# A change to a kernel

A Trainium2 kernel in raw Bass. Each change is traced through the code before it is run; then its result is given, and at the end why.

## The inputs

From the reference program:

~~~python
kernel_name = 'mk_gnn_preln_d2_gnn_r64_388e84'
~~~

The reference program's inputs, by name, type and shape:

~~~text
x: float32 [50000, 256]
src: int32 [12500]
dst: int32 [12500]
edge_attr_64: float32 [12500, 64]
edge_weight: float32 [12500]
L0_gnn_ln_g: float32 [256]
L0_gnn_ln_b: float32 [256]
L0_gnn_Wq: float32 [256, 256]
L0_gnn_bq: float32 [256]
L0_gnn_Wk: float32 [256, 256]
L0_gnn_bk: float32 [256]
L0_gnn_Wv: float32 [256, 256]
L0_gnn_bv: float32 [256]
L0_gnn_Wo: float32 [256, 256]
L0_gnn_bo: float32 [256]
L0_gnn_Wdk: float32 [256, 64]
L0_gnn_bdk: float32 [256]
L0_gnn_Wdv: float32 [256, 64]
L0_gnn_bdv: float32 [256]
L1_gnn_W: float32 [256, 256]
L1_gnn_b: float32 [256]
L1_gnn_W1: float32 [256, 256]
L1_gnn_b1: float32 [256]
L1_gnn_W2: float32 [256, 256]
L1_gnn_b2: float32 [256]
~~~

## The kernel

This version passes the check below. Parts that the changes do not touch are left out, as marked.

~~~python
from contextlib import ExitStack
import concourse.bass as bass
from concourse import mybir
P = 128
D = 256
R = 64
N = 50000
E = 12500
KC = D // P
EC = -(-E // P)
ET = E - (EC - 1) * P
G = 4
GN = G * P
NG = -(-N // GN)
GT = (N - (NG - 1) * GN) // G
COLS = NG * G
ROWS = NG * GN
assert ROWS - N >= P
MESSAGE_STEPS = 11
PAIR_STEPS = 5
NODE_STEPS = 9
EP = EC // 2
FILLS_FIRST = 60
FILLS_STEP = 5
CUTOFF = 5.0
EPS = 1e-5
PI = 3.14159265358979
F32 = mybir.dt.float32
BF16 = mybir.dt.bfloat16
F16 = mybir.dt.float16
I32 = mybir.dt.int32
ALU = mybir.AluOpType
ACT = mybir.ActivationFunctionType
class Step:
    def __init__(self, off, reg=None, unroll=1):
        self.off, self.reg, self.unroll = off, reg, unroll
    def back(self, n):
        return Step(self.off - n, self.reg, self.unroll)
    def within(self, count):
        return self.reg is not None or 0 <= self.off < count
    def past(self, n):
        return self.reg is not None or self.off >= n
    def value(self, add=0, times=1):
        if self.reg is None:
            return (self.off + add) * times
        return self.reg * (self.unroll * times) + (self.off + add) * times
    def slot(self, ring):
        return self.off % ring
    def pair(self):
        return self.off // 2 % 2
    def turns(self, ring, times=16, add=1):
        if self.reg is None:
            return times * (self.off // ring + add)
        return self.reg * (times * (self.unroll // ring)) + times * (self.off // ring + add)
def run_steps(eng, count, depth, unroll, warm, body):
    first = -(-(depth + warm) // unroll)
    last = (count - 1) // unroll
    for s in range(first * unroll):
        body(Step(s))
    with eng.Fori(first, last) as reg:
        for u in range(unroll):
            body(Step(u, reg, unroll))
    for s in range(last * unroll, count + depth):
        body(Step(s))
def build(nc, x, src, dst, edge_attr, edge_weight, ln_g, ln_b, Wq, bq, Wk, bk, Wv, bv, Wo, bo,
          Wdk, bdk, Wdv, bdv, W, b, W1, b1, W2, b2, out):
    ctx = ExitStack()
    with ctx:
        def sb(name, shape, dt=F32):
            return ctx.enter_context(nc.sbuf_tensor(name, shape, dt))
        def ring(name, n, shape, dt=F32):
            return [sb(f"{name}{i}", shape, dt) for i in range(n)]
        def sem(name):
            return ctx.enter_context(nc.semaphore(name))
        def sems(name, n):
            return [sem(f"{name}_{i}") for i in range(n)]
        sums0 = nc.dram_tensor("sums0_dram", (ROWS, D), F32).ap()
        sums1 = nc.dram_tensor("sums1_dram", (ROWS, D), F32).ap()
        table = nc.dram_tensor("table_dram", (P * COLS, 1), F32).ap()
        bank = ctx.enter_context(nc.psum_tensor("bank", [P, 8, 512], F32))
        identity = sb("identity", [P, P])
        before = sb("before", [P, 2 * P])
# ... lines 83 to 107 left out
        def temp(shape, dt=F32):
            return place(early, shape, dt)
# ... lines 110 to 164 left out
        s_fill, s_fill1, s_table = sem("s_fill"), sem("s_fill1"), sem("s_table")
        s_hot, s_hotw, s_hotmm, s_pass = sem("s_hot"), sem("s_hotw"), sem("s_hotmm"), sem("s_pass")
        s_fillrow, s_tab_sb, s_cos, s_zero = sem("s_fillrow"), sem("s_tab_sb"), sem("s_cos"), sem("s_zero")
        s_deg, s_rsq = sem("s_deg"), sem("s_rsq")
        s_endsf, s_turned, s_ready = sem("s_endsf"), sem("s_turned"), sem("s_ready")
        CG = ring("cg_", 3, [P, G, 2 * D])
        fill_b, fill_0 = CG[0][:, 0:2, :], CG[0][:, 2:4, :]
# ... lines 172 to 177 left out
        st = ring("st_", 2, [P, 4, 6])
        mv = ring("mv_", 2, [P, 4, 2])
        ve = ring("ve_", 2, [P, 4, 1])
        rs = ring("rs_", 2, [P, 4, 1])
        nb = ring("nb_", 2, [P, 4, 1])
        zT = ring("zT_", 2, [P, 2 * KC, P])
        aT = ring("aT_", 2, [R + 1, P])
        DS = ring("ds_", 2, [P, 2 * D])
        KD = ring("kd_", 2, [P, D])
# ... lines 187 to 191 left out
        EQ = ring("eq_", 2, [P, P])
        MSG = ring("msg_", 2, [P, D])
        ST = ring("stt_", 2, [P, KC, P])
        UB4 = sb("ub4", [P, 4, D])
        UB = [UB4[:, i, :] for i in range(4)]
# ... lines 197 to 207 left out
        def halved(t, i):
            return t[:, 2 * i:2 * i + 2, :].rearrange("p a d -> p (a d)").rearrange("p (a d) -> p a d", a=4)
# ... lines 210 to 213 left out
        EN = ring("en_", 2, [P, 2, 2 * P])
# ... lines 215 to 219 left out
        n_ic, n_row, n_c0, n_sc = sem("n_ic"), sems("n_row", 2), sems("n_c0", 2), sem("n_sc")
        (n_x1, n_st, n_mv, n_ve, n_rs, n_nb, n_h, n_eq, n_cnt, n_en, n_fst, n_idx, n_U, n_UB) = [
            sem("n_" + n) for n in "x1 st mv ve rs nb h eq cnt en fst idx U UB".split()]
        def part(width):
            return place(late, [P, width])
        X = [part(G * D) for _ in range(4)]
        X1 = [part(G * D) for _ in range(8)]
        H = [part(G * D) for _ in range(2)]
        H1 = [part(G * D) for _ in range(2)]
        AG = [part(G * D) for _ in range(2)]
        hT = [part(KC * GN) for _ in range(2)]
        rT = [part(KC * GN) for _ in range(2)]
        rooms = [t[:, 2 * i:2 * i + 2, :].rearrange("p a d -> p (a d)") for t in CG for i in range(2)]
        S0 = rooms[2:6]
        S1 = rooms[0:2] + [part(G * D) for _ in range(2)]
        b_st = ring("b_st_", 2, [P, 2 * G, 6])
        b_mv = ring("b_mv_", 2, [P, 2 * G, 2])
        b_ve, b_rs, b_nb = (ring(f"b_{n}_", 2, [P, 2 * G, 1]) for n in ("ve", "rs", "nb"))
        g_x, g_s0, g_s1, g_out = sems("g_x", 4), sems("g_s0", 4), sems("g_s1", 4), sems("g_out", 8)
        (g_st, g_mv, g_ve, g_rs, g_rsd, g_nb, g_h, g_xh, g_x1, g_h1, g_ag, g_T, g_hT, g_m1, g_rT, g_m2, g_fin) = [
            sem("g_" + n) for n in "st mv ve rs rsd nb h xh x1 h1 ag T hT m1 rT m2 fin".split()]
        s_end2 = sem("s_end2")
        def pass_on(eng, *waits):
            for s, v in waits:
                eng.wait_ge(s, v)
            if not all(isinstance(v, int) for _, v in waits):
                eng.sem_inc(s_pass)
        block = ctx.enter_context(nc.Block())
        @block.sync
        def _(sp):
            sp.wait_ge(s_zero, 1)
            full = (EC - 1) * P
            for i, t in enumerate((src, dst, edge_weight)):
                to = e_rows[:, i, :] if t.dtype == F32 else e_rows[:, i, :].bitcast(I32)
                sp.dma_start(to[0:EC - 1, :], t[0:full].rearrange("(c p) -> c p", p=P)).then_inc(s_rows, 16)
                sp.dma_start(to[EC - 1:EC, 0:ET], t[full:E].rearrange("(c p) -> c p", c=1)).then_inc(s_rows, 16)
            for i, w in enumerate((Wq, Wk, Wv, Wo, W)):
                sp.dma_start(w_raw[:, i, :, :], w.rearrange("(c p) k -> p c k", p=P)).then_inc(s_ldw, 16)
            for i, w in enumerate((Wdk, Wdv)):
                sp.dma_start(wd_raw[:, i, :, :], w.rearrange("(c p) k -> p c k", p=P)).then_inc(s_ldw, 16)
            sp.dma_start(w1_raw[:, :, :], W1.rearrange("(c p) k -> p c k", p=P)).then_inc(s_ldw, 16)
            sp.dma_start(w2_sb[:, :, :], W2.rearrange("(c p) k -> p c k", p=P)).then_inc(s_ldw, 16)
            with nc.allow_non_contiguous_dma(reason="256 numbers, one a partition"):
                for t, v in ((g_col, ln_g), (b_col, ln_b), (b0_col, b), (b1_col, b1)):
                    sp.dma_start(t[:, :], v.rearrange("(c p) -> p c", p=P)).then_inc(s_ldw, 16)
            for i, v in enumerate((bq, bk, bv, b2)):
                sp.dma_start(rows3[:, i * D:(i + 1) * D],
                             v.rearrange("(a d) -> a d", a=1).broadcast_to([3, D])).then_inc(s_ldw, 16)
            for i, v in enumerate((bdk, bdv)):
                sp.dma_start(wd_t[R:R + 1, i * D:(i + 1) * D], v.rearrange("(a d) -> a d", a=1)).then_inc(s_ldw, 16)
            sp.wait_ge(s_zero, 2)
            rows_b = fill_b.rearrange("p a d -> p (a d)")
            rows_0 = fill_0.rearrange("p a d -> p (a d)")
            for r in range(G):
                sp.dma_start(rows_b[:, r * D:(r + 1) * D],
                             bo.rearrange("(a d) -> a d", a=1).broadcast_to([P, D])).then_inc(s_fillrow, 16)
            def group(t, k, parts=P):
                return t[bass.ds(k.value(0, GN), parts * G), :].rearrange("(p j) d -> p (j d)", j=G)
            sp.wait_ge(s_fillrow, 16 * G)
            for i in range(FILLS_FIRST):
                sp.dma_start(group(sums0, Step(i)), rows_b).then_inc(s_fill, 16)
            sp.wait_ge(s_tab_sb, 1)
            sp.dma_start(table.rearrange("(p c) k -> p (c k)", p=P), dinv[:, :]).then_inc(s_table, 16)
            def load_edges(s):
                k = s
                if k.within(EC):
                    n = k.off if k.reg is None else None
                    rows = ET if n == EC - 1 else P
                    if k.past(4):
                        pass_on(sp, (m_T, k.value(-3)))
                    sp.dma_start(attr[k.slot(4)][0:rows, :],
                                 edge_attr[bass.ds(k.value(0, P), rows), :]).then_inc(m_attr[k.slot(4)], 16)
                    if k.past(4):
                        pass_on(sp, (m_eq, k.value(-3)))
                    sp.dma_start(row_d[k.slot(4)][:, 0:rows],
                                 dst[bass.ds(k.value(0, P), rows)].rearrange("(a e) -> a e", a=1)
                                 .broadcast_to([P, rows])).then_inc(m_row[k.slot(4)], 16)
                    sp.dma_start(group(sums1, k), rows_0).then_inc(s_fill1, 16)
                    if k.reg is None:
                        at0 = FILLS_FIRST + FILLS_STEP * k.off
                        for i in range(at0, min(at0 + FILLS_STEP, NG)):
                            sp.dma_start(group(sums0, Step(i)), rows_b).then_inc(s_fill, 16)
            assert NG == EC and NG - FILLS_FIRST <= 8 * FILLS_STEP
            run_steps(sp, EC, 0, 4, 8, load_edges)
            def load_src(s):
                k = s
                if k.within(EP):
                    rows = E - (EP - 1) * 2 * P if k.reg is None and k.off == EP - 1 else 2 * P
                    if k.past(2):
                        pass_on(sp, (n_eq, k.value(-1)))
                    sp.dma_start(row_s[k.slot(2)][:, 0:rows],
                                 src[bass.ds(k.value(0, 2 * P), rows)].rearrange("(a e) -> a e", a=1)
                                 .broadcast_to([P, rows])).then_inc(n_row[k.slot(2)], 16)
            run_steps(sp, EP, 0, 4, 4, load_src)
            sp.wait_ge(s_end2, 1)
            STORE = NODE_STEPS + 1
            def nodes(s):
                k = s
                if k.within(NG):
                    parts = GT if k.reg is None and k.off == NG - 1 else P
                    if k.past(4):
                        pass_on(sp, (g_xh, k.value(-3)))
                    sp.dma_start(X[k.slot(4)][0:parts, :],
                                 group(x, k, parts)).then_inc(g_x[k.slot(4)], 16)
                    if not k.past(1):
                        sp.wait_ge(n_idx, EP)
                        sp.wait_ge(n_U, EP)
                    if k.past(4):
                        pass_on(sp, (g_x1, k.value(-3)))
                    sp.dma_start(S0[k.slot(4)][0:parts, :], group(sums0, k, parts)).then_inc(g_s0[k.slot(4)], 16)
                k = s.back(2)
                if k.within(NG):
                    parts = GT if k.reg is None and k.off == NG - 1 else P
                    if not k.past(1):
                        sp.wait_ge(n_sc, 32 * EP)
                    if k.past(4):
                        pass_on(sp, (g_ag, k.value(-3)))
                    sp.dma_start(S1[k.slot(4)][0:parts, :], group(sums1, k, parts)).then_inc(g_s1[k.slot(4)], 16)
                k = s.back(STORE)
                if k.within(NG):
                    parts = GT if k.reg is None and k.off == NG - 1 else P
                    pass_on(sp, (g_fin, k.value(1)))
                    sp.dma_start(group(out, k, parts), X1[k.slot(8)][0:parts, :]).then_inc(g_out[k.slot(8)], 16)
            run_steps(sp, NG, STORE + 1, 8, 4, nodes)
            for q in range(8):
                sp.wait_ge(g_out[q], 16 * ((NG - q + 7) // 8))
        @block.gpsimd
        def _(pool):
            c = [0]
            def link(ins):
                c[0] += 1
                ins.then_inc(s_const, 1)
                pool.wait_ge(s_const, c[0])
            link(pool.memset(ones[:, :], 1.0))
            link(pool.memset(before[:, 0:P], 1.0))
            link(pool.affine_select(out=identity[:, :], in_=ones[:, :], compare_op=ALU.is_equal, fill=0.0,
                                    base=0, pattern=[[-1, P]], channel_multiplier=1))
# ... lines 357 to 364 left out
            last_entry = pool.to_reg(P * COLS - 1)
            def inv_sqrt(var, to, ready, done, k):
                width = var.shape[1]
                pool.wait_ge(ready, k.value(1))
                pool.tensor_tensor(to, var, minus_half[:, 0:width].rearrange("p (a b) -> p a b", b=1),
                                   ALU.pow).then_inc(done, 1)
            def scatter_add(sums, idx, rows, done):
                pool.indirect_dma_start(sums, bass.IndirectOffsetOnAxis(idx, 0), rows, None,
                                        bounds_check=last_row, compute_op=ALU.add).then_inc(done, 16)
            def gather(to, table, idx, bound, done):
                pool.indirect_dma_start(to, None, table, bass.IndirectOffsetOnAxis(idx, 0), bounds_check=bound,
                                        oob_is_err=True).then_inc(done, 16)
            def messages(s):
# ... lines 378 to 393 left out
                if k.within(EC):
                    if not k.past(1):
                        pool.wait_ge(s_table, 16)
                    gather(tab_d[pair][:, half, :], table, ib[pair][:, half, 2:3], last_entry, m_tab[pair])
                k = s.back(11)
# ... lines 399 to 406 left out
            run_steps(pool, EC, MESSAGE_STEPS, 4, 4, messages)
            pool.wait_ge(m_sc, 16 * EC)
            def messages2(s):
                k = s
# ... lines 411 to 421 left out
                k = s.back(5)
                if k.within(EP):
                    w = [(n_UB, k.value(1)), (n_idx, k.value(1))]
                    if k.past(1):
                        w.append((n_sc, k.value(0, 32)))
                    else:
                        w.append((s_fill1, 16 * NG))
                    pass_on(pool, *w)
                    for i in range(2):
                        scatter_add(sums1, sidx2[k.slot(4)][:, i:i + 1], UB[2 * k.slot(2) + i], n_sc)
            run_steps(pool, EP, PAIR_STEPS, 4, 4, messages2)
            def nodes(s):
                k = s
                if k.within(NG + 2):
                    inv_sqrt(b_ve[k.slot(2)][:, :, :], b_rs[k.slot(2)][:, :, :], g_ve, g_rs, k)
            run_steps(pool, NG, NODE_STEPS, 8, 4, nodes)
        @block.vector
        def _(dve):
            c = [0]
            def link(ins):
                c[0] += 1
                ins.then_inc(s_dve, 1)
                dve.wait_ge(s_dve, c[0])
            dve.memset(e_rows[:, :, :], 0.0).then_inc(s_zero, 1)
            dve.memset(fill_0, 0.0).then_inc(s_zero, 1)
            link(dve.memset(half_pi[:, :], PI / 2))
            link(dve.memset(ones3[:, :], 1.0))
# ... lines 449 to 490 left out
            link(dve.tensor_scalar(cut[:, :], away[:, :], PI / CUTOFF, None, ALU.mult))
            dve.tensor_scalar(cut[:, :], cut[:, :], PI, None, ALU.min).then_inc(s_cos, 1)
            dve.wait_ge(s_cos, 2)
            link(dve.tensor_scalar(cut[:, :], cut[:, :], 0.5, 0.5, ALU.mult, ALU.add))
# ... lines 495 to 497 left out
            def col(t, k, i=None):
                if i is not None:
                    return t[:, bass.ds(k.value(0), 1), i]
                at0 = t[:, bass.ds(k.value(0), 1)]
                return at0 if len(t.shape) == 2 else at0.rearrange("p a b -> p (a b)")
            def hot(s):
                k = s
                q = k.slot(4)
                if k.past(4):
                    dve.wait_ge(s_hotmm, k.value(-3))
                dve.tensor_scalar(hot_p[q][:, 0, :], iota_p[:, :], col(pkey, k, 1), None, ALU.is_equal)
                dve.tensor_copy(ew_now[q][:, :], ew_part[:, bass.ds(k.value(0), 1), :]
                                .rearrange("p a b -> p (a b)")).then_inc(s_hot, 1)
                dve.tensor_scalar(hot_c[q][:, :], iota_c[:, :], col(ckey, k, 1), None, ALU.is_equal)
                dve.tensor_scalar(hot_p[q][:, 1, :], iota_p[:, :], col(pkey, k, 1), col(ew_part, k, 0),
                                  ALU.is_equal, ALU.mult).then_inc(s_hot, 1)
# ... lines 514 to 541 left out
            def pair_of(t, k, *i):
                return t[(slice(None), bass.ds(k.value(0), 2), *i)]
            def indices(k):
                dve.tensor_copy(ib[k.pair()][:, :, :], pair_of(look, k, slice(None))).then_inc(m_ib, 1)
            def messages(s):
                a, h, t, m, f = s.back(1), s.back(3), s.back(5), s.back(7), s.back(9)
                u, q, v = s.back(1), m.slot(2), s.back(2)
                if v.within(EC + 2):
                    dve.wait_ge(m_rs, v.value(1))
                    dve.scalar_tensor_tensor(nb[v.slot(2)][:, :, :], mv[v.slot(2)][:, :, 0:1], -1.0,
                                             rs[v.slot(2)][:, :, :], ALU.mult, ALU.mult).then_inc(m_nb, 1)
                if m.within(EC):
                    dve.wait_ge(m_qkv, m.value(1))
                    dve.wait_ge(m_ds, m.value(1))
                    dve.tensor_tensor(KD[q][:, :], bank[:, 2 + q, 0:D], DS[q][:, 0:D], ALU.mult).then_inc(m_kd, 1)
                if a.within(EC):
                    dve.wait_ge(m_x[a.slot(4)], a.turns(4, 32))
                    for i in range(2):
                        ins = dve.bn_stats(st[u.slot(2)][:, i, :], X2[a.slot(4)][:, i, :])
# ... lines 561 to 570 left out
                if m.within(EC):
                    dve.wait_ge(m_row[m.slot(4)], m.turns(4))
                    if m.past(2):
                        dve.wait_ge(m_S, m.value(-1))
                    dve.tensor_scalar(EQ[q][:, :], row_d[m.slot(4)][:, :], col(dst_f, m), None,
                                      ALU.is_equal).then_inc(m_eq, 1)
                if u.within(EC + 2):
                    pass_on(dve, (m_st, u.value(1)))
                    for i in [0, 1] * a.within(EC) + [2, 3] * h.within(EC):
                        ins = dve.bn_aggr(mv[u.slot(2)][:, i, :], st[u.slot(2)][:, i, :])
                    ins.then_inc(m_mv, 1)
                if f.within(EC):
                    dve.wait_ge(m_S, f.value(1))
                    dve.tensor_copy(ST[f.slot(2)][:, :, :].rearrange("p k e -> p (k e)"),
                                    bank[:, 5, 0:KC * P]).then_inc(m_ST, 1)
                if u.within(EC + 2):
                    dve.wait_ge(m_mv, u.value(1))
                    dve.tensor_scalar(ve[u.slot(2)][:, :, :], mv[u.slot(2)][:, :, 1:2], EPS, None,
                                      ALU.add).then_inc(m_ve, 1)
# ... lines 590 to 609 left out
                if last:
                    dve.wait_ge(m_fst, f.turns(2, 1))
                    if f.past(4):
                        dve.wait_ge(m_sc, f.value(-3, 16))
                    dve.tensor_scalar(sidx[z][:, :], fst[z][:, :], dump_f[:, 0:1], None, ALU.add).then_inc(m_idx, 1)
                if a.within(EC) and a.slot(2) == 1:
                    dve.wait_ge(m_tab[a.pair()], a.turns(4, 32))
                    dve.tensor_tensor(pair_of(norm, a.back(1)), tab_d[a.pair()][:, :, 0],
                                      pair_of(ew_f, a.back(1)), ALU.mult).then_inc(m_keep, 1)
# ... lines 619 to 623 left out
            def cols(t, k, *i):
                return t[(slice(None), bass.ds(k.value(0, 2), 2), *i)]
            def ends(k):
                dve.tensor_copy(ic[k.slot(2)][:, :], cols(look, k, 0)).then_inc(n_ic, 1)
            ends(Step(0))
            def messages2(s):
                v = s.back(2)
                z = v.slot(2)
                if v.within(EP):
                    dve.wait_ge(n_rs, v.value(1))
                    dve.scalar_tensor_tensor(nb[z][:, 0:2, :], mv[z][:, 0:2, 0:1], -1.0,
                                             rs[z][:, 0:2, :], ALU.mult, ALU.mult).then_inc(n_nb, 1)
                a = s.back(1)
                q = a.slot(2)
                if a.within(EP):
                    dve.wait_ge(n_c0[q], a.turns(2, 32))
                    if a.past(2):
                        dve.wait_ge(n_h, a.value(-1))
                    dve.tensor_tensor(X1e[q], cols(kept, a, slice(None)), C0[q], ALU.add).then_inc(n_x1, 1)
                    dve.wait_ge(n_row[q], a.turns(2))
                    for i in range(2):
                        ins = dve.tensor_scalar(EQ2[q][:, i, :], row_s[q][:, :],
# ... lines 646 to 660 left out
                    dve.wait_ge(n_mv, a.value(1))
                    dve.tensor_scalar(ve[q][:, 0:2, :], mv[q][:, 0:2, 1:2], EPS, None, ALU.add).then_inc(n_ve, 1)
                    if a.past(2):
                        dve.wait_ge(n_U, a.value(-1))
                    for i in range(2):
                        ins = dve.tensor_scalar(EN[q][:, i, :], EQ2[q][:, i, :],
# ... lines 667 to 672 left out
                if k.within(EP):
# ... lines 674 to 676 left out
                    dve.tensor_scalar(sidx2[k.slot(4)][:, :], fst2[k.slot(4)][:, :], dump_f[:, 0:1], None,
                                      ALU.add).then_inc(n_idx, 1)
                k = s.back(-1)
                if k.within(EP):
                    if k.past(2):
                        pass_on(dve, (n_c0[k.slot(2)], k.back(2).turns(2, 32)))
                    ends(k)
            run_steps(dve, EP, PAIR_STEPS, 4, 4, messages2)
            dve.wait_ge(n_x1, EP)
            dve.sem_inc(s_end2)
            for i in range(2):
                link(dve.memset(b_mv[i][:, :, :], 0.0))
            def nodes(s):
                a, v, h = s, s.back(1), s.back(2)
                z = v.slot(2)
                if v.within(NG + 2):
                    r = s.back(3)
                    dve.wait_ge(g_rs, v.value(1))
                    if r.within(NG):
                        dve.tensor_tensor(b_rs[z][:, G:2 * G, 0], b_rs[z][:, G:2 * G, 0],
                                          dinv2[:, bass.ds(r.value(0, G), G)], ALU.mult).then_inc(g_rsd, 1)
                        dve.wait_ge(g_rsd, r.value(1))
                    dve.scalar_tensor_tensor(b_nb[z][:, :, :], b_mv[z][:, :, 0:1], -1.0, b_rs[z][:, :, :],
                                             ALU.mult, ALU.mult).then_inc(g_nb, 1)
                if h.within(NG):
                    dve.wait_ge(g_h, h.value(1))
                    if h.past(8):
                        dve.wait_ge(g_out[h.slot(8)], h.back(8).turns(8))
                    dve.tensor_tensor(X1[h.slot(8)], X[h.slot(4)], H[h.slot(2)], ALU.add).then_inc(g_xh, 1)
                if a.within(NG):
                    dve.wait_ge(g_x[a.slot(4)], a.turns(4))
                    for j in range(G):
                        ins = dve.bn_stats(b_st[a.slot(2)][:, j, :], X[a.slot(4)][:, j * D:(j + 1) * D])
                if h.within(NG):
                    dve.wait_ge(g_xh, h.value(1))
                    dve.wait_ge(g_s0[h.slot(4)], h.turns(4))
                    dve.tensor_tensor(X1[h.slot(8)], X1[h.slot(8)], S0[h.slot(4)], ALU.add).then_inc(g_x1, 1)
                    dve.wait_ge(g_x1, h.value(1))
                    for j in range(G):
                        ins = dve.bn_stats(b_st[a.slot(2)][:, G + j, :], X1[h.slot(8)][:, j * D:(j + 1) * D])
                if a.within(NG + 2):
                    ins.then_inc(g_st, 1)
                    pass_on(dve, (g_st, a.value(1)))
                    for j in list(range(G)) * a.within(NG) + list(range(G, 2 * G)) * h.within(NG):
                        ins = dve.bn_aggr(b_mv[a.slot(2)][:, j, :], b_st[a.slot(2)][:, j, :])
                    ins.then_inc(g_mv, 1)
                    dve.wait_ge(g_mv, a.value(1))
                    dve.tensor_scalar(b_ve[a.slot(2)][:, :, :], b_mv[a.slot(2)][:, :, 1:2], EPS, None,
                                      ALU.add).then_inc(g_ve, 1)
                k = s.back(4)
                if k.within(NG):
                    dve.wait_ge(g_h1, k.value(1))
                    if k.past(2):
                        dve.wait_ge(g_T, k.value(-1))
                    dve.wait_ge(g_s1[k.slot(4)], k.turns(4))
                    for j in range(G):
                        at0 = slice(j * D, (j + 1) * D)
                        ins = dve.scalar_tensor_tensor(AG[k.slot(2)][:, at0], S1[k.slot(4)][:, at0],
                                                       dinv[:, bass.ds(k.value(0, G) + j, 1)],
                                                       H1[k.slot(2)][:, at0], ALU.mult, ALU.add)
                    ins.then_inc(g_ag, 1)
                k = s.back(8)
                if k.within(NG):
                    dve.wait_ge(g_m2, k.value(1))
                    to = 4 + 2 * k.slot(2)
                    dve.tensor_tensor(X1[k.slot(8)], X1[k.slot(8)],
                                      bank[:, to:to + 2, :].rearrange("p a b -> p (a b)"), ALU.add).then_inc(g_fin, 1)
            run_steps(dve, NG, NODE_STEPS, 8, 4, nodes)
        @block.scalar
        def _(act):
            act.wait_ge(s_cos, 1)
            act.wait_ge(s_dve, 1)
            act.activation(cut[:, :], cut[:, :], ACT.Sin, bias=half_pi[:, 0:1], scale=-1.0).then_inc(s_cos, 1)
            for i in range(3):
                act.wait_ge(s_pre_pe, 2 + i)
# ... lines 752 to 761 left out
            def hot(s):
                q = s.slot(4)
                act.wait_ge(s_hot, s.value(0, 2) + 1)
                if s.past(4):
                    act.wait_ge(s_hotmm, s.value(-3))
                for i in (1, 2):
                    ins = act.activation(hot_p[q][:, 1 + i, :], hot_p[q][:, 0, :], ACT.Copy,
                                         scale=ew_now[q][:, i:i + 1])
                ins.then_inc(s_hotw, 1)
# ... lines 771 to 818 left out
            def messages2(s):
                k = s.back(4)
                q = k.slot(2)
                if k.within(EP):
                    act.wait_ge(n_U, k.value(1))
                    if k.past(2):
                        act.wait_ge(n_sc, k.value(-1, 32))
# ... lines 826 to 828 left out
                q = k.slot(2)
                if k.within(EP):
                    act.wait_ge(n_nb, k.value(1))
                    if k.past(2):
                        act.wait_ge(n_U, k.value(-1))
                    for i in range(2):
                        ins = act.activation(H1e[q][:, i, :], X1e[q][:, i, :], ACT.Relu, bias=nb[q][:, i, :],
                                             scale=rs[q][:, i, :])
                    ins.then_inc(n_h, 1)
            run_steps(act, EP, PAIR_STEPS, 4, 4, messages2)
            def nodes(s):
                k = s.back(5)
                if k.within(NG):
                    act.wait_ge(g_T, k.value(1))
                    if k.past(2):
                        act.wait_ge(g_m1, k.value(-1))
                    for c in range(KC):
                        ins = act.activation(hT[k.slot(2)][:, c * GN:(c + 1) * GN], bank[:, c, :], ACT.Copy)
                    ins.then_inc(g_hT, 1)
                k = s.back(3)
                if k.within(NG):
                    act.wait_ge(g_nb, k.value(3))
                    if k.past(2):
                        act.wait_ge(g_ag, k.value(-1))
                    for j in range(G):
                        ins = act.activation(H1[k.slot(2)][:, j * D:(j + 1) * D], X1[k.slot(8)][:, j * D:(j + 1) * D],
                                             ACT.Relu, bias=b_nb[k.slot(2)][:, G + j, :],
                                             scale=b_rs[k.slot(2)][:, G + j, :])
                    ins.then_inc(g_h1, 1)
                k = s.back(1)
                if k.within(NG):
                    act.wait_ge(g_nb, k.value(1))
                    if k.past(2):
                        act.wait_ge(g_xh, k.value(-1))
                    for j in range(G):
                        ins = act.activation(H[k.slot(2)][:, j * D:(j + 1) * D], X[k.slot(4)][:, j * D:(j + 1) * D],
                                             ACT.Relu, bias=b_nb[k.slot(2)][:, j, :], scale=b_rs[k.slot(2)][:, j, :])
                    ins.then_inc(g_h, 1)
                k = s.back(6)
                if k.within(NG):
                    act.wait_ge(g_m1, k.value(1))
                    if k.past(2):
                        act.wait_ge(g_m2, k.value(-1))
                    for c in range(KC):
                        ins = act.activation(rT[k.slot(2)][:, c * GN:(c + 1) * GN], bank[:, 2 + c, :], ACT.Relu,
                                             bias=b01_col[:, c:c + 1])
                    ins.then_inc(g_rT, 1)
            run_steps(act, NG, NODE_STEPS, 8, 4, nodes)
        @block.tensor
        def _(pe):
# ... lines 879 to 885 left out
            pe.wait_ge(s_ldw, 16 * 19)
            def turned(to, w):
                for k in range(KC):
                    for o in range(KC):
                        ins = pe.transpose(bank[:, to, k * D + o * P:k * D + (o + 1) * P],
                                           w[:, o, k * P:(k + 1) * P], identity[:, :])
                ins.then_inc(s_pre_pe, 1)
# ... lines 893 to 901 left out
            def hot(s):
                k = s
                q = k.slot(4)
                first, last = k.reg is None and k.off == 0, k.reg is None and k.off == EC - 1
                for i in range(3):
                    pe.wait_ge(*((s_hot, k.value(1, 2)) if i == 0 else (s_hotw, k.value(1))))
                    ins = pe.matmul(bank[:, 2, 0:COLS], hot_p[q][:, 1 + i, :], hot_c[q][:, :],
                                    start=first and i == 0, stop=last and i == 2)
                ins.then_inc(s_hotmm, 1)
# ... lines 911 to 928 left out
            def messages(s):
                k = s.back(5)
                if k.within(EC):
                    pe.wait_ge(m_z, k.value(1))
                    pe.wait_ge(m_attr[k.slot(4)], k.turns(4))
                    if k.past(1):
                        pe.wait_ge(m_zT, k.value(0))
# ... lines 936 to 982 left out
            def messages2(s):
                k = s.back(3)
                q = k.slot(2)
                if k.within(EP):
                    pe.wait_ge(n_en, k.value(1))
                    pe.wait_ge(n_h, k.value(1))
                    if k.past(2):
                        pe.wait_ge(n_UB, k.value(-1))
                    for to in range(2):
                        for i in range(2):
                            ins = pe.matmul(bank[:, q, to * D:(to + 1) * D], EN[q][:, i, to * P:(to + 1) * P],
                                            H1e[q][:, i, :], start=(i == 0), stop=(i == 1))
                    ins.then_inc(n_U, 1)
            run_steps(pe, EP, PAIR_STEPS, 4, 4, messages2)
            def nodes(s):
                k = s.back(5)
                if k.within(NG):
                    pe.wait_ge(g_ag, k.value(1))
                    if k.past(1):
                        pe.wait_ge(g_hT, k.value(0))
                    for c in range(KC):
                        for j in range(G):
                            ins = pe.transpose(bank[:, c, j * P:(j + 1) * P],
                                               AG[k.slot(2)][:, j * D + c * P:j * D + (c + 1) * P], identity[:, :])
                    ins.then_inc(g_T, 1)
                k = s.back(6)
                if k.within(NG):
                    pe.wait_ge(g_hT, k.value(1))
                    if k.past(1):
                        pe.wait_ge(g_rT, k.value(0))
                    for m in range(KC):
                        for c in range(KC):
                            ins = pe.matmul(bank[:, 2 + m, :], w01[:, c, m * P:(m + 1) * P],
                                            hT[k.slot(2)][:, c * GN:(c + 1) * GN], start=(c == 0),
                                            stop=(c == KC - 1))
                    ins.then_inc(g_m1, 1)
                k = s.back(7)
                if k.within(NG):
                    pe.wait_ge(g_rT, k.value(1))
                    if k.past(2):
                        pe.wait_ge(g_fin, k.value(-1))
                    for j in range(G):
                        to = bank[:, 4 + 2 * k.slot(2) + j // 2, (j % 2) * D:(j % 2 + 1) * D]
                        pe.matmul(to, ones3[:, :], bias3[:, 3 * D:], start=True, stop=False)
                        for c in range(KC):
                            ins = pe.matmul(to, rT[k.slot(2)][:, c * GN + j * P:c * GN + (j + 1) * P], w2_sb[:, c, :],
                                            start=False, stop=(c == KC - 1))
                    ins.then_inc(g_m2, 1)
            run_steps(pe, NG, NODE_STEPS, 8, 4, nodes)
_INS = ['x', 'src', 'dst', 'edge_attr_64', 'edge_weight', 'L0_gnn_ln_g', 'L0_gnn_ln_b', 'L0_gnn_Wq', 'L0_gnn_bq',
        'L0_gnn_Wk', 'L0_gnn_bk', 'L0_gnn_Wv', 'L0_gnn_bv', 'L0_gnn_Wo', 'L0_gnn_bo', 'L0_gnn_Wdk', 'L0_gnn_bdk',
        'L0_gnn_Wdv', 'L0_gnn_bdv', 'L1_gnn_W', 'L1_gnn_b', 'L1_gnn_W1', 'L1_gnn_b1', 'L1_gnn_W2', 'L1_gnn_b2']
def kernel(**inputs):
# ... lines 1036 to 1040 left out
    for name in _INS:
        a = np.ascontiguousarray(inputs[name])
        arrays[f"in_{name}_dram"] = a
        args.append(nc.dram_tensor(f"in_{name}_dram", a.shape, mybir.dt.from_np(a.dtype), kind="ExternalInput").ap())
    args.append(nc.dram_tensor("out_0_dram", (N, D), F32, kind="ExternalOutput").ap())
# ... lines 1046 to 1049 left out
~~~

## The check

Each version is built for the chip and then run in the instruction-level simulator with its race detector on. The run must end, and the outputs must be finite and agree with the reference within bounds. A version can fail by a data race, a semaphore race, a deadlock, NaN or inf, wrong values, a read of memory that it has not written, or a refusal by the build. The simulator fills memory that was never written with NaN and refuses most reads of bytes that still belong to an earlier tile. The race detector takes semaphore waits and drains, with what follows from them, as order. Queue order serves between TensorE's matmuls and transposes, except in the row-tile case below; on another engine it does not order a compute instruction's write after an earlier compute instruction's read, whatever the distance. It also counts as data races, when nothing orders them, two engines on one PSUM bank and 32-partition quadrant, reads included; two matmuls from different row tiles of one tiling mode into one bank and quadrant; and two Pool instructions in which different Q7 cores both read or both write the same 16 partitions, the cores being counted from each operand's start partition. A wait on an engine's compute instruction covers its earlier compute instructions. Most reads of SBUF or PSUM bytes last written under another tensor's name are refused, padding included.

## Change 1, to the kernel above

~~~diff
--- before.py
+++ after.py
@@ -18,9 +18,9 @@
 assert ROWS - N >= P
 MESSAGE_STEPS = 11
 PAIR_STEPS = 5
-NODE_STEPS = 9
+NODE_STEPS = 10
 EP = EC // 2
-FILLS_FIRST = 60
+FILLS_FIRST = 64
 FILLS_STEP = 5
 CUTOFF = 5.0
 EPS = 1e-5
@@ -230,20 +230,23 @@
         hT = [part(KC * GN) for _ in range(2)]
         rT = [part(KC * GN) for _ in range(2)]
         rooms = [t[:, 2 * i:2 * i + 2, :].rearrange("p a d -> p (a d)") for t in CG for i in range(2)]
-        S0 = rooms[2:6]
-        S1 = rooms[0:2] + [part(G * D) for _ in range(2)]
+        S1 = rooms[2:6]
         b_st = ring("b_st_", 2, [P, 2 * G, 6])
         b_mv = ring("b_mv_", 2, [P, 2 * G, 2])
         b_ve, b_rs, b_nb = (ring(f"b_{n}_", 2, [P, 2 * G, 1]) for n in ("ve", "rs", "nb"))
         g_x, g_s0, g_s1, g_out = sems("g_x", 4), sems("g_s0", 4), sems("g_s1", 4), sems("g_out", 8)
-        (g_st, g_mv, g_ve, g_rs, g_rsd, g_nb, g_h, g_xh, g_x1, g_h1, g_ag, g_T, g_hT, g_m1, g_rT, g_m2, g_fin) = [
-            sem("g_" + n) for n in "st mv ve rs rsd nb h xh x1 h1 ag T hT m1 rT m2 fin".split()]
+        (g_st, g_mv, g_ve, g_rs, g_rsd, g_nb, g_h, g_xh, g_h1, g_ag, g_T, g_hT, g_m1, g_rT, g_m2, g_fin) = [
+            sem("g_" + n) for n in "st mv ve rs rsd nb h xh h1 ag T hT m1 rT m2 fin".split()]
         s_end2 = sem("s_end2")
         def pass_on(eng, *waits):
             for s, v in waits:
                 eng.wait_ge(s, v)
             if not all(isinstance(v, int) for _, v in waits):
                 eng.sem_inc(s_pass)
+        def group(t, k, parts=P):
+            return t[bass.ds(k.value(0, GN), parts * G), :].rearrange("(p j) d -> p (j d)", j=G)
+        def parts_of(k):
+            return GT if k.reg is None and k.off == NG - 1 else P
         block = ctx.enter_context(nc.Block())
         @block.sync
         def _(sp):
@@ -253,6 +256,12 @@
                 to = e_rows[:, i, :] if t.dtype == F32 else e_rows[:, i, :].bitcast(I32)
                 sp.dma_start(to[0:EC - 1, :], t[0:full].rearrange("(c p) -> c p", p=P)).then_inc(s_rows, 16)
                 sp.dma_start(to[EC - 1:EC, 0:ET], t[full:E].rearrange("(c p) -> c p", c=1)).then_inc(s_rows, 16)
+            sp.wait_ge(s_zero, 2)
+            rows_b = fill_b.rearrange("p a d -> p (a d)")
+            rows_0 = fill_0.rearrange("p a d -> p (a d)")
+            for r in range(G):
+                sp.dma_start(rows_b[:, r * D:(r + 1) * D],
+                             bo.rearrange("(a d) -> a d", a=1).broadcast_to([P, D])).then_inc(s_fillrow, 16)
             for i, w in enumerate((Wq, Wk, Wv, Wo, W)):
                 sp.dma_start(w_raw[:, i, :, :], w.rearrange("(c p) k -> p c k", p=P)).then_inc(s_ldw, 16)
             for i, w in enumerate((Wdk, Wdv)):
@@ -267,14 +276,6 @@
                              v.rearrange("(a d) -> a d", a=1).broadcast_to([3, D])).then_inc(s_ldw, 16)
             for i, v in enumerate((bdk, bdv)):
                 sp.dma_start(wd_t[R:R + 1, i * D:(i + 1) * D], v.rearrange("(a d) -> a d", a=1)).then_inc(s_ldw, 16)
-            sp.wait_ge(s_zero, 2)
-            rows_b = fill_b.rearrange("p a d -> p (a d)")
-            rows_0 = fill_0.rearrange("p a d -> p (a d)")
-            for r in range(G):
-                sp.dma_start(rows_b[:, r * D:(r + 1) * D],
-                             bo.rearrange("(a d) -> a d", a=1).broadcast_to([P, D])).then_inc(s_fillrow, 16)
-            def group(t, k, parts=P):
-                return t[bass.ds(k.value(0, GN), parts * G), :].rearrange("(p j) d -> p (j d)", j=G)
             sp.wait_ge(s_fillrow, 16 * G)
             for i in range(FILLS_FIRST):
                 sp.dma_start(group(sums0, Step(i)), rows_b).then_inc(s_fill, 16)
@@ -282,6 +283,11 @@
             sp.dma_start(table.rearrange("(p c) k -> p (c k)", p=P), dinv[:, :]).then_inc(s_table, 16)
             def load_edges(s):
                 k = s
+                if k.reg is None and k.off == 4:
+                    for i in range(FILLS_FIRST, NG):
+                        if (i - FILLS_FIRST) % FILLS_STEP == 0:
+                            sp.wait_ge(m_mv, (i - FILLS_FIRST) // FILLS_STEP + 1)
+                        sp.dma_start(group(sums0, Step(i)), rows_b).then_inc(s_fill, 16)
                 if k.within(EC):
                     n = k.off if k.reg is None else None
                     rows = ET if n == EC - 1 else P
@@ -294,13 +300,12 @@
                     sp.dma_start(row_d[k.slot(4)][:, 0:rows],
                                  dst[bass.ds(k.value(0, P), rows)].rearrange("(a e) -> a e", a=1)
                                  .broadcast_to([P, rows])).then_inc(m_row[k.slot(4)], 16)
+                k = s.back(LATER)
+                if k.within(EC):
                     sp.dma_start(group(sums1, k), rows_0).then_inc(s_fill1, 16)
-                    if k.reg is None:
-                        at0 = FILLS_FIRST + FILLS_STEP * k.off
-                        for i in range(at0, min(at0 + FILLS_STEP, NG)):
-                            sp.dma_start(group(sums0, Step(i)), rows_b).then_inc(s_fill, 16)
-            assert NG == EC and NG - FILLS_FIRST <= 8 * FILLS_STEP
-            run_steps(sp, EC, 0, 4, 8, load_edges)
+            LATER = 8
+            assert NG == EC
+            run_steps(sp, EC, LATER, 4, 4, load_edges)
             def load_src(s):
                 k = s
                 if k.within(EP):
@@ -316,30 +321,23 @@
             def nodes(s):
                 k = s
                 if k.within(NG):
-                    parts = GT if k.reg is None and k.off == NG - 1 else P
                     if k.past(4):
                         pass_on(sp, (g_xh, k.value(-3)))
-                    sp.dma_start(X[k.slot(4)][0:parts, :],
-                                 group(x, k, parts)).then_inc(g_x[k.slot(4)], 16)
-                    if not k.past(1):
-                        sp.wait_ge(n_idx, EP)
-                        sp.wait_ge(n_U, EP)
-                    if k.past(4):
-                        pass_on(sp, (g_x1, k.value(-3)))
-                    sp.dma_start(S0[k.slot(4)][0:parts, :], group(sums0, k, parts)).then_inc(g_s0[k.slot(4)], 16)
-                k = s.back(2)
-                if k.within(NG):
-                    parts = GT if k.reg is None and k.off == NG - 1 else P
+                    sp.dma_start(X[k.slot(4)][0:parts_of(k), :], group(x, k, parts_of(k))
+                                 ).then_inc(g_x[k.slot(4)], 16)
+                k = s.back(4)
+                if k.within(NG):
                     if not k.past(1):
                         sp.wait_ge(n_sc, 32 * EP)
                     if k.past(4):
                         pass_on(sp, (g_ag, k.value(-3)))
-                    sp.dma_start(S1[k.slot(4)][0:parts, :], group(sums1, k, parts)).then_inc(g_s1[k.slot(4)], 16)
+                    sp.dma_start(S1[k.slot(4)][0:parts_of(k), :], group(sums1, k, parts_of(k))
+                                 ).then_inc(g_s1[k.slot(4)], 16)
                 k = s.back(STORE)
                 if k.within(NG):
-                    parts = GT if k.reg is None and k.off == NG - 1 else P
                     pass_on(sp, (g_fin, k.value(1)))
-                    sp.dma_start(group(out, k, parts), X1[k.slot(8)][0:parts, :]).then_inc(g_out[k.slot(8)], 16)
+                    sp.dma_start(group(out, k, parts_of(k)), X1[k.slot(8)][0:parts_of(k), :]
+                                 ).then_inc(g_out[k.slot(8)], 16)
             run_steps(sp, NG, STORE + 1, 8, 4, nodes)
             for q in range(8):
                 sp.wait_ge(g_out[q], 16 * ((NG - q + 7) // 8))
@@ -431,8 +429,15 @@
                         scatter_add(sums1, sidx2[k.slot(4)][:, i:i + 1], UB[2 * k.slot(2) + i], n_sc)
             run_steps(pool, EP, PAIR_STEPS, 4, 4, messages2)
             def nodes(s):
+                k = s.back(2)
+                if k.within(NG):
+                    pass_on(pool, (g_xh, k.value(1)))
+                    pool.dma_start(X1[k.slot(8)][0:parts_of(k), :], group(sums0, k, parts_of(k)),
+                                   accum_op=ALU.add).then_inc(g_s0[k.slot(4)], 16)
                 k = s
-                if k.within(NG + 2):
+                if k.within(NG + 3):
+                    if k.reg is None and k.off > NG + 1:
+                        pool.wait_ge(g_h1, k.value(-4))
                     inv_sqrt(b_ve[k.slot(2)][:, :, :], b_rs[k.slot(2)][:, :, :], g_ve, g_rs, k)
             run_steps(pool, NG, NODE_STEPS, 8, 4, nodes)
         @block.vector
@@ -687,10 +692,9 @@
             for i in range(2):
                 link(dve.memset(b_mv[i][:, :, :], 0.0))
             def nodes(s):
-                a, v, h = s, s.back(1), s.back(2)
+                a, v, h, r, t = s, s.back(1), s.back(2), s.back(4), s.back(3)
                 z = v.slot(2)
-                if v.within(NG + 2):
-                    r = s.back(3)
+                if v.within(NG + 3):
                     dve.wait_ge(g_rs, v.value(1))
                     if r.within(NG):
                         dve.tensor_tensor(b_rs[z][:, G:2 * G, 0], b_rs[z][:, G:2 * G, 0],
@@ -707,23 +711,26 @@
                     dve.wait_ge(g_x[a.slot(4)], a.turns(4))
                     for j in range(G):
                         ins = dve.bn_stats(b_st[a.slot(2)][:, j, :], X[a.slot(4)][:, j * D:(j + 1) * D])
-                if h.within(NG):
-                    dve.wait_ge(g_xh, h.value(1))
-                    dve.wait_ge(g_s0[h.slot(4)], h.turns(4))
-                    dve.tensor_tensor(X1[h.slot(8)], X1[h.slot(8)], S0[h.slot(4)], ALU.add).then_inc(g_x1, 1)
-                    dve.wait_ge(g_x1, h.value(1))
+                k = s.back(9)
+                if k.within(NG):
+                    dve.wait_ge(g_m2, k.value(1))
+                    to = 4 + 2 * k.slot(2)
+                    dve.tensor_tensor(X1[k.slot(8)], X1[k.slot(8)],
+                                      bank[:, to:to + 2, :].rearrange("p a b -> p (a b)"), ALU.add).then_inc(g_fin, 1)
+                if t.within(NG):
+                    dve.wait_ge(g_s0[t.slot(4)], t.turns(4))
                     for j in range(G):
-                        ins = dve.bn_stats(b_st[a.slot(2)][:, G + j, :], X1[h.slot(8)][:, j * D:(j + 1) * D])
-                if a.within(NG + 2):
+                        ins = dve.bn_stats(b_st[a.slot(2)][:, G + j, :], X1[t.slot(8)][:, j * D:(j + 1) * D])
+                if a.within(NG + 3):
                     ins.then_inc(g_st, 1)
                     pass_on(dve, (g_st, a.value(1)))
-                    for j in list(range(G)) * a.within(NG) + list(range(G, 2 * G)) * h.within(NG):
+                    for j in list(range(G)) * a.within(NG) + list(range(G, 2 * G)) * t.within(NG):
                         ins = dve.bn_aggr(b_mv[a.slot(2)][:, j, :], b_st[a.slot(2)][:, j, :])
                     ins.then_inc(g_mv, 1)
                     dve.wait_ge(g_mv, a.value(1))
                     dve.tensor_scalar(b_ve[a.slot(2)][:, :, :], b_mv[a.slot(2)][:, :, 1:2], EPS, None,
                                       ALU.add).then_inc(g_ve, 1)
-                k = s.back(4)
+                k = s.back(5)
                 if k.within(NG):
                     dve.wait_ge(g_h1, k.value(1))
                     if k.past(2):
@@ -735,12 +742,6 @@
                                                        dinv[:, bass.ds(k.value(0, G) + j, 1)],
                                                        H1[k.slot(2)][:, at0], ALU.mult, ALU.add)
                     ins.then_inc(g_ag, 1)
-                k = s.back(8)
-                if k.within(NG):
-                    dve.wait_ge(g_m2, k.value(1))
-                    to = 4 + 2 * k.slot(2)
-                    dve.tensor_tensor(X1[k.slot(8)], X1[k.slot(8)],
-                                      bank[:, to:to + 2, :].rearrange("p a b -> p (a b)"), ALU.add).then_inc(g_fin, 1)
             run_steps(dve, NG, NODE_STEPS, 8, 4, nodes)
         @block.scalar
         def _(act):
@@ -837,7 +838,7 @@
                     ins.then_inc(n_h, 1)
             run_steps(act, EP, PAIR_STEPS, 4, 4, messages2)
             def nodes(s):
-                k = s.back(5)
+                k = s.back(6)
                 if k.within(NG):
                     act.wait_ge(g_T, k.value(1))
                     if k.past(2):
@@ -845,15 +846,15 @@
                     for c in range(KC):
                         ins = act.activation(hT[k.slot(2)][:, c * GN:(c + 1) * GN], bank[:, c, :], ACT.Copy)
                     ins.then_inc(g_hT, 1)
-                k = s.back(3)
-                if k.within(NG):
-                    act.wait_ge(g_nb, k.value(3))
+                k = s.back(4)
+                if k.within(NG):
+                    act.wait_ge(g_nb, k.value(4))
                     if k.past(2):
                         act.wait_ge(g_ag, k.value(-1))
                     for j in range(G):
                         ins = act.activation(H1[k.slot(2)][:, j * D:(j + 1) * D], X1[k.slot(8)][:, j * D:(j + 1) * D],
-                                             ACT.Relu, bias=b_nb[k.slot(2)][:, G + j, :],
-                                             scale=b_rs[k.slot(2)][:, G + j, :])
+                                             ACT.Relu, bias=b_nb[k.back(-3).slot(2)][:, G + j, :],
+                                             scale=b_rs[k.back(-3).slot(2)][:, G + j, :])
                     ins.then_inc(g_h1, 1)
                 k = s.back(1)
                 if k.within(NG):
@@ -864,7 +865,7 @@
                         ins = act.activation(H[k.slot(2)][:, j * D:(j + 1) * D], X[k.slot(4)][:, j * D:(j + 1) * D],
                                              ACT.Relu, bias=b_nb[k.slot(2)][:, j, :], scale=b_rs[k.slot(2)][:, j, :])
                     ins.then_inc(g_h, 1)
-                k = s.back(6)
+                k = s.back(7)
                 if k.within(NG):
                     act.wait_ge(g_m1, k.value(1))
                     if k.past(2):
@@ -995,7 +996,7 @@
                     ins.then_inc(n_U, 1)
             run_steps(pe, EP, PAIR_STEPS, 4, 4, messages2)
             def nodes(s):
-                k = s.back(5)
+                k = s.back(6)
                 if k.within(NG):
                     pe.wait_ge(g_ag, k.value(1))
                     if k.past(1):
@@ -1005,7 +1006,7 @@
                             ins = pe.transpose(bank[:, c, j * P:(j + 1) * P],
                                                AG[k.slot(2)][:, j * D + c * P:j * D + (c + 1) * P], identity[:, :])
                     ins.then_inc(g_T, 1)
-                k = s.back(6)
+                k = s.back(7)
                 if k.within(NG):
                     pe.wait_ge(g_hT, k.value(1))
                     if k.past(1):
@@ -1016,7 +1017,7 @@
                                             hT[k.slot(2)][:, c * GN:(c + 1) * GN], start=(c == 0),
                                             stop=(c == KC - 1))
                     ins.then_inc(g_m1, 1)
-                k = s.back(7)
+                k = s.back(8)
                 if k.within(NG):
                     pe.wait_ge(g_rT, k.value(1))
                     if k.past(2):
~~~

### Trace

1. The hunks in order.
- NODE_STEPS goes 9 to 10 and FILLS_FIRST 60 to 64.
- S0 goes, S1 becomes `rooms[2:6]` (CG[1], CG[2]), g_x1 goes, and `group` and `parts_of` move to build scope.
- The writes of fill_b and their s_fillrow increments move before the weight loads.
- `load_edges`: the remaining sums0 fills go to step 4 behind m_mv, the sums1 fills to `back(LATER)`, and the depth and warm counts change.
- SP `nodes`: the S0 loads and the waits on n_idx and n_U go; S1 moves from back(2) to back(4).
- Pool `nodes`: a DMA adds sums0 into X1 and increments g_s0; inv_sqrt runs to NG+3 with a late wait on g_h1.
- DVE: r is back(4), t is back(3), the final add moves to back(9) and earlier in the body, and AG moves to back(5).
- ACT: stages 5/3/6 become 6/4/7, with g_nb + 4 and slot back(-3). PE: stages 5/6/7 become 6/7/8.

2. Constants. N=50000 gives NG=98 and GT=(50000-49664)/4=84. E=12500 gives EC=98 and EP=49. `assert NG == EC` holds.

3. Early fill rows. `sp.wait_ge(s_zero, 2)` precedes the writes into CG[0][:, 0:2], and `sp.wait_ge(s_fillrow, 16 * G)` still precedes the first fill. DVE issues both memsets first, so SP does not wait on a weight. This closes.

4. Can the m_mv waits deadlock? Fills 64..97 wait for m_mv 1..7 before edge 4's attr and row are loaded. m_mv reaches 7 at DVE step 7 (u=6). There `m` is edge 0, needing m_qkv 1, m_ds 1 and m_row[0]. PE reads attr at back(5), so edge 4's attr is first needed at PE step 9; row 4 is first needed at DVE step 11. Step 7 needs neither. The DVE gather wait for a=6 uses X2, not attr. The table DMA comes before `load_edges`. The Pool gather and scatter lines are partly left out; back(11) is the stage after the tab gather, later than step 7. No cycle shows.

5. run_steps(sp, 98, 8, 4, 4): first=3, last=24; static 0..11, loop 12..95, static 96..105. back(8) at reg 3, u 0 is row block 4, following block 3 at step 11. The last step, 105, gives block 97. That makes 98 fills, which meets `s_fill1, 16 * NG`. Edge 97 is static, so it gets ET rows. `LATER` is bound before the call.

6. S1 in CG[1] and CG[2]: do the removed n_idx and n_U waits matter? The first S1 load waits for `n_sc, 32 * EP`. Every scatter waited for n_UB and n_idx, and ACT waited for n_U before UB. So n_sc covers both. Fill rows in CG[0] are no longer overwritten at all.

7. X[1..3] loads formerly came after n_idx and n_U in SP's order; now only s_end2 (n_x1 = EP) stands before them. Does their memory still serve messages2? `place` and some messages2 operands are left out. X[0] already loaded behind s_end2 alone, and the printed readers behind n_U are EN (its own ring) and H1e, whose location is left out. Nothing printed shows an overlap. This stays a residual risk. The other `part` tiles keep their places because only the last two calls were removed.

8. The new Pool DMA. X1 is SBUF, sums0 is DRAM, both fp32. The Trainium skill's DMA page says accumulation during DMA is for SWDGE, and this is issued from Pool. It warns that an accumulate races any other access to the same bytes. Before it: `pass_on(pool, (g_xh, k.value(1)))`, so the add X+H is complete. After it: DVE waits for g_s0 before bn_stats. ACT reads X1 after g_nb, which follows. sums0 was closed by `pool.wait_ge(m_sc, 16 * EC)`. A row is 1024 fp32, under the CCE limit of 2048 elements.

9. Two increments in flight on g_s0[q]? Tile k+4's DMA waits for g_xh k+5, made in DVE step k+6; DVE waited for tile k in step k+3. They do not overlap.

10. Normalisation slots. Tile t's stats come in DVE step t+3, in slot (t+3)%2. Pool step t+3 makes b_rs; DVE step t+4 has v=t+3 and r=t, so dinv2 is right. g_nb then is t+4. ACT waits for `k.value(4)` and uses `k.back(-3).slot(2)`, the same parity. Tile 97 needs g_nb 101, and v.within(101) gives 101.

11. Reuse of b_rs. Pool step s overwrites the slot read by H of tile s-2 and H1 of tile s-5. In DVE step s, g_h covers H, and ACT issues H1 of s-5 before it. This holds to s=99, where h=97. At s=100 h is out of range, but `pool.wait_ge(g_h1, k.value(-4))` is 96 and covers tile 95. That needs g_nb 99 and g_ag 94, available from DVE steps 99 and 98, so no cycle.

12. b_mv at step 100: is the aggregate ordered after step 99's read by the nb operation? `pass_on(dve, (g_st, a.value(1)))` waits for a later DVE instruction and covers that read. For b_nb at v=100, DVE step 100 has waited for g_h1 96. `ins` at 98..100 comes from t=95..97.

13. A middle trip, DVE step 50. Needed from the other engines: g_rs 50 (Pool 49), g_h of tile 48 (ACT 49), g_out of tile 40 (SP 51), g_x of tile 50 (SP 50), g_m2 of tile 41 (PE 49), g_s0 of tile 47 (Pool 49), g_h1 of tile 45 (ACT 49), g_T of tile 43 (PE 49), g_s1 of tile 45 (SP 49). SP step 51 needs g_xh 48, g_ag 44 (tile 43, DVE 48) and g_fin 41 (tile 40, DVE 49). PE 49 needs g_ag of tile 43, g_hT of tile 42 and earlier, and rT of tile 41, all from steps at most 48. Pool 50 needs g_xh of tile 48, made earlier in DVE 50 than its g_ve. There is no cycle.

14. Ends. DVE/ACT/PE/Pool: static 0..15, loop 16..95, static 96..107. The final add for tile 97 is at 106. SP runs to 109 and stores 97 at 108. Pool tile 97 is at step 99, static, so 84 partitions. Stale upper partitions hold finite earlier data and are not stored.

15. PSUM. PE tile k into banks 4+2*(k%2) waits for g_fin k-1; DVE reads the other pair meanwhile. Banks 0..1 wait for g_hT, banks 2..3 for g_rT. The first transposes follow g_ag, which follows n_sc, so the U evacuation is over.

16. Weighing. No printed fault survives. The riskiest new access is the accumulate into X1, closed by the g_xh wait before and `dve.wait_ge(g_s0[t.slot(4)], t.turns(4))` after. The residual doubt is a data race on the earlier X[1..3] loads in memory whose placement is left out. A pass is expected.

Verdict before the run: it passes the check (chance of passing: 80 in 100).

### Result

The version passed the check.

## Why change 1 passed

A near version failed with a data race:

~~~text
RaceCondition: Single-core race (core 0)
WRITE(b_rs_0) without proper synchronization with prior op READ(b_rs_0) which is Activation instruction #2286, but this WRITE is only synchronized with Activation instructions through #2283.
Prior Instruction I-5854 : ACT Activation wait:S[g_ag]>=94 out=[dt.float32@kept_set+15360:[[25088, 128], [1, 256]]] in=[dt.float32@kept_set+11264:[[25088, 128], [1, 256]], dt.float32@b_nb_0_set+4:[[8, 128], [1, 1]], dt.float32@b_rs_0_set+4:[[8, 128], [1, 1]], 0] func=ActivationFunctionType.Relu 
[cut]
~~~

From that version to this one:

~~~diff
--- before.py
+++ after.py
@@ -437,4 +437,6 @@
                 k = s
                 if k.within(NG + 3):
+                    if k.reg is None and k.off > NG + 1:
+                        pool.wait_ge(g_h1, k.value(-4))
                     inv_sqrt(b_ve[k.slot(2)][:, :, :], b_rs[k.slot(2)][:, :, :], g_ve, g_rs, k)
             run_steps(pool, NG, NODE_STEPS, 8, 4, nodes)
~~~

The weak place is the reuse of `b_rs` at the tail. `inv_sqrt` in Pool step s rewrites the slot that H of tile s-2 and H1 of tile s-5 read. Up to step 99, DVE waits on `g_h` before its `g_ve`. ACT issues H1 of s-5 before H of s-2, so `g_ve` covers both.

At step 100, `h.within(NG)` is false (h=98). The last `g_h` wait, count 98, covers ACT only through H of tile 97, with H1 of tile 94 before it. DVE's `g_h1` wait for tile 95 comes after that step's `g_ve`. So only `pool.wait_ge(g_h1, k.value(-4))`, count 96, orders the reads by H1 of tile 95 before the write. Its guard `k.off > NG + 1` holds for step 100 alone.

The near version lacks exactly this wait. Its message names a write of `b_rs_0` against an Activation Relu that reads it, with `wait:S[g_ag]>=94`. H1 waits for `k.value(-1)`, so k=95, and (95+3)%2 is slot 0.

The rule comes from the check and the message: a write after another engine's read needs a wait chain that covers that read. No deadlock follows. That H1 needs `g_nb` 99 and `g_ag` 94, from DVE steps 99 and 98.

The trace in hindsight. The forecast was right. Step 11 decided it: it found that `h` runs out at s=100 and closed the gap with `g_h1` 96. The near version's message confirms that exact pair, tile 95 in slot 0. 

Step 7 rested on left-out placement of the messages2 operands, and the pass settles that doubt for the simulator. Step 6's "no longer overwritten at all" for CG[0], and step 4's account of the Pool stages of `messages`, also rested on left-out lines. The pass shows that neither led to a fault. The choice of Pool for the accumulate DMA and its element limit in step 8 stood on the DMA page, and the build and run accepted the DMA. Behaviour on a chip is not run.

To carry over. When a pipeline gains a stage, check the steps just past the tile count: a wait guarded by `within(NG)` may have been what ordered a ring slot's reuse after another engine's read. Count which reader the last such wait covers.
